# Window attention and a routed convolution and frequency block over sixteen images

A Trainium2 kernel in raw Bass, and a series of changes to it. Each change is traced through the code, then its result is given.

The kernel runs a windowed attention block on image `i` while a convolution and frequency block works on image `n`, one image behind. Each compute engine issues `swin_only(0)`, then fifteen bodies `both(n, n + 1)`, then `conv_only(IMAGES - 1)`. Attention goes through eight window pairs: `scores` on the tensor engine, `bias_max` and `row_sums` on the vector engine, `exponent` and copies on the scalar engine, and `less_max` and `normalise` on GpSimd, with `score` and `prob` held in rotating slots. The convolution taps accumulate in `hv` and `py`, and the pyramid parts borrow `kC`, `nC` and a piece of `k_heads`. Cumulative semaphores, whose thresholds are computed from `n`, `i` and `j`, order the engines, and drains order dependent steps within one engine.

## The inputs

The reference program's inputs, by name, type and shape:

~~~text
x: float32 [16, 128, 32, 32]
L0_conv_ln1_g: float32 [128]
L0_conv_ln1_b: float32 [128]
L0_conv_qkv_w: float32 [384, 128]
L0_conv_qkv_b: float32 [384]
L0_conv_proj_w: float32 [128, 128]
L0_conv_proj_b: float32 [128]
L0_conv_rpb_table: float32 [225, 8]
L0_conv_ln2_g: float32 [128]
L0_conv_ln2_b: float32 [128]
L0_conv_w1: float32 [512, 128]
L0_conv_b1: float32 [512]
L0_conv_w2: float32 [128, 512]
L0_conv_b2: float32 [128]
L0_conv_rpi: int32 [64, 64]
L1_conv_in_w: float32 [128, 128, 1, 1]
L1_conv_in_b: float32 [128]
L1_conv_out_w: float32 [128, 128, 1, 1]
L1_conv_out_b: float32 [128]
L1_conv_dilh_w: float32 [128, 1, 1, 7]
L1_conv_dilv_w: float32 [128, 1, 7, 1]
L1_conv_pyr_w: float32 [4, 32, 4, 3, 3]
L1_conv_pyr_b: float32 [4, 32]
L1_conv_fuse_w: float32 [128, 1, 1, 1]
L1_conv_fuse_b: float32 [128]
L1_conv_dw11_w: float32 [128, 1, 1, 1]
L1_conv_dw11_b: float32 [128]
L1_conv_cr_w: float32 [3, 128, 1, 3, 3]
L1_conv_cr_b: float32 [3, 128]
L1_conv_batt_w1: float32 [16, 128, 1, 1]
L1_conv_batt_b1: float32 [16]
L1_conv_batt_w2: float32 [5, 16, 1, 1]
L1_conv_batt_b2: float32 [5]
L1_conv_conv_w: float32 [128, 128, 1, 1]
L1_conv_conv_b: float32 [128]
L1_conv_fac_w: float32 [128, 128, 1, 1]
L1_conv_fac_b: float32 [128]
L1_conv_fgm_w1: float32 [128, 128, 1, 1]
L1_conv_fgm_b1: float32 [128]
L1_conv_fgm_w2: float32 [128, 128, 1, 1]
L1_conv_fgm_b2: float32 [128]
L1_conv_fgm_alpha: float32 [128, 1, 1]
L1_conv_fgm_beta: float32 [128, 1, 1]
L1_conv_fgm_boost: float32 [128, 1, 1]
L1_conv_vis_w: float32 [1, 128, 3, 3]
L1_conv_vis_b: float32 [1]
L1_conv_base_weights: float32 [5]
~~~

## The kernel

This version passes the check below. Parts that the changes do not touch are left out, as marked.

~~~python
from contextlib import ExitStack
import numpy as np
import concourse.bass as bass
from concourse import mybir
F32 = mybir.dt.float32
I32 = mybir.dt.int32
ALU = mybir.AluOpType
ACT = mybir.ActivationFunctionType
AX = mybir.AxisListType
IMAGES, C, SIDE = 16, 128, 32
TOK = SIDE * SIDE
P = 128
CH = TOK // P
HALF = TOK // 2
WS, HEADS = 8, 8
WT = WS * WS
HD = C // HEADS
WIN = TOK // WT
PAIRS = WIN // 2
HP = HEADS // 2
FF = 512
FC = FF // P
LN_EPS = 1e-5
DILS = (1, 6, 12, 20)
PAD = max(DILS)
SP = SIDE + 2 * PAD
S1 = SIDE + 2
AXIS_DIL, AXIS_TAPS = 11, 7
REL = (2 * WS - 1) ** 2
BATT = C // 8
ROUTES = 5
# ... lines 32 to 37 left out
COLS, NCOLS = layout(
# ... lines 39 to 42 left out
ROWS, NROWS = layout(("proj_b", C), ("fgm_b1", C), ("fgm_b2", C), ("boost", C), ("batt_b2", ROUTES),
                     ("base", ROUTES))
MATS, NMATS = layout(
# ... lines 46 to 48 left out
CONS, NCONS = layout(
# ... lines 50 to 107 left out
def swin_conv_kernel(nc, x, cols, rows, mats, cons, rel_index, out):
    with ExitStack() as ctx:
        def sb(name, *free, dt=F32):
            return ctx.enter_context(nc.sbuf_tensor(name, [P, *free], dt))
        def sem(name):
            return ctx.enter_context(nc.semaphore(name))
# ... lines 114 to 118 left out
        def col(name, k=0):
            return cols_sb[:, COLS[name][0] + k:COLS[name][0] + k + 1]
# ... lines 121 to 137 left out
        two_b1 = sb("two_b1", P)
        rel_bias = sb("rel_bias", HEADS * WT)
        boost = sb("boost", CH, C)
        base = sb("base", ROUTES)
# ... lines 142 to 146 left out
        xT = sb("xT", CH, C)
        x1T = xT
        resT = sb("resT", CH, C)
        nT = sb("nT", CH, C)
        nC = sb("nC", TOK)
        qC, kC = sb("qC", TOK), sb("kC", TOK)
        k_heads = sb("k_heads", WIN, HEADS, WT)
        hidden = k_heads[:, 0:8].rearrange("p a h k -> p (a h k)").rearrange("p (f t) -> p f t", f=FC)
        v_pair = sb("v_pair", WIN, HP, 2, HD)
        score = sb("score", 3, HEADS, WT)
        prob = sb("prob", 2, HEADS * WT)
        probT = sb("probT", 2, HP, P)
        stats, mv = sb("stats", CH, 6), sb("mv", CH, 2)
        std, rstd = sb("std", CH), sb("rstd", CH)
        row_max, row_sum, row_inv = sb("row_max", 3, HEADS), sb("row_sum", 3, HEADS), sb("row_inv", 3, HEADS)
        parts = (kC, nC, kC, nC, kC, k_heads[:, 14:16].rearrange("p w h k -> p (w h k)"), kC,
                 k_heads[:, 14:16].rearrange("p w h k -> p (w h k)"), kC)
        xm = sb("xm", TOK)
        act = sb("act", SP, SP)
        hor, ver, pyr = sb("hor", S1, S1), sb("ver", S1, S1), sb("pyr", S1, S1)
        hv, py = sb("hv", SIDE, SIDE), sb("py", SIDE, SIDE)
        xs = sb("xs", TOK)
        xe, xo = sb("xe", TOK), sb("xo", TOK)
        fft = sb("fft", 4, TOK)
# ... lines 171 to 183 left out
        bank = [ctx.enter_context(nc.psum_tensor(f"bank{i}", [P, HALF], F32)) for i in range(8)]
# ... lines 185 to 291 left out
        hv_sb = sem("hv_sb")
        py_sb = sem("py_sb")
        part_sb = sem("part_sb")
        part_added = sem("part_added")
# ... lines 296 to 300 left out
        def grid(ap):
            return ap.rearrange("p (h w) -> p h w", w=SIDE)
# ... lines 303 to 305 left out
            return ap[:, 256 * a:256 * a + 256].rearrange("p (b r s) -> p b r s", b=4, r=WS)
        xs_hw = xs.rearrange("p (w h) -> p h w", w=SIDE)
        act_in = act[:, PAD:PAD + SIDE, PAD:PAD + SIDE]
        DVE_HEADS, ACT_HEADS = range(0, 5), range(5, HEADS)
        def head_mask(h):
            at = CONS["head_mask"][0] + h
            return cons_sb[:, at:at + 1]
        block = ctx.enter_context(nc.Block())
        LOADS = 5
        PYR_TAPS = (0, 0, 2, 3, 4, 4, 5, 6, 7, 9)
        SLOT_TAPS = (1, 2, 4, 6, 7, 8, 9, 10, 11)
        @block.sync
        def _(sp):
            sp.dma_start(cons_sb[:], cons).then_inc(loaded, 16)
            sp.dma_start(mats_sb[:], mats).then_inc(loaded, 16)
            sp.dma_start(cols_sb[:], cols).then_inc(loaded, 16)
            sp.dma_start(rows_sb[:], rows.broadcast_to([P, NROWS])).then_inc(loaded, 16)
            sp.dma_start(k_heads[:, 0:8].rearrange("p a h k -> p (a h k)").bitcast(I32),
                         rel_index.broadcast_to([P, WT * WT])).then_inc(loaded, 16)
            sp.dma_start(x_in[:], x[0]).then_inc(x_loaded, 16)
            def load(i):
# ... lines 327 to 331 left out
            load(1)
            with sp.Fori(0, IMAGES - 2) as n:
                load(n + 2)
                store(n)
            store(IMAGES - 2)
            store(IMAGES - 1)
            sp.wait_ge(stored, 16 * IMAGES)
        @block.tensor
        def _(pe):
# ... lines 341 to 350 left out
            oh = [k_heads[:, 8:16].rearrange("p a h k -> p (a h k)"), fft[:].rearrange("p a t -> p (a t)")]
            rel_bank = bank[2].rearrange("p (h k) -> p h k", h=HEADS)
            pe.wait_ge(onehot_ready, 2)
            for key in range(WT):
                for w in range(2):
                    for c in range(2):
                        last = pe.matmul(rel_bank[64 * w:64 * w + 64, :, key], oh[c][:, key * WT:(key + 1) * WT],
                                         table[:, c], start=(c == 0), stop=(c == 1))
            last.then_inc(rel_ps, 1)
# ... lines 360 to 401 left out
            def scores(i, j):
                if j == 0:
                    pe.wait_ge(kh_dve, i + 1)
                    pe.wait_ge(kh_act, i + 1)
                    pe.wait_ge(q_sb, 2 * i + 2)
                if j < 2:
                    pe.wait_ge(k_sb, 2 * i + j + 1)
                else:
                    pe.wait_ge(s_biased, 8 * i + j - 1)
                for e in range(2):
                    w = 2 * j + e
                    last = pe.matmul(bank[2 + j % 2][64 * e:64 * e + 64, :], qC[:, w * WT:(w + 1) * WT],
                                     k_heads[:, w].rearrange("p h k -> p (h k)"), start=True, stop=True)
                last.then_inc(s_ps, 1)
            def prob_transposes(i, j):
                pe.wait_ge(p_sb, 8 * i + j + 1)
                if j == 0:
                    pe.wait_ge(v_sb, 2 * i + 2)
                else:
                    pe.wait_ge(pT_sb, 8 * i + j)
                for g in range(HP):
                    last = pe.transpose(bank[0][:, g * P:(g + 1) * P], prob[:, j % 2, g * P:(g + 1) * P], ident)
                last.then_inc(pT_ps, 1)
            def values(i, j):
                pe.wait_ge(pT_sb, 8 * i + j + 1)
                if j == 4:
                    pe.wait_ge(o_sb, 2 * i + 1)
                for e in range(2):
                    w = 2 * j + e
                    for g in range(HP):
                        last = pe.matmul(bank[1][32 * g:32 * g + 32, (w % 8) * WT:(w % 8 + 1) * WT],
                                         v_pair[:, w, g].rearrange("p e d -> p (e d)"),
                                         probT[:, j % 2, g, e * WT:(e + 1) * WT], start=True, stop=True)
                last.then_inc(o_ps, 1)
            def project(i, k):
                pe.wait_ge(o_sb, 2 * i + k + 1)
                pe.wait_ge(s_biased, 8 * i + 7 + k)
                multiply4(bank[2 + k], attn_out, k, w_proj).then_inc(proj_ps, 1)
# ... lines 440 to 503 left out
            def edge_spread(n):
# ... lines 505 to 508 left out
                for k in range(2):
# ... lines 510 to 512 left out
                    last.then_inc(eb_ps, 1)
            def pyramid(n, k, taps):
                pe.wait_ge(act_sb, 2 * n + 2)
                for t in taps:
# ... lines 517 to 575 left out
            def last_odd(n):
                for k in range(2):
                    pe.wait_ge(to_sb, 2 * n + k + 1)
                    multiply4(bank[4 + k], fd, k, con("idft_h")).then_inc(bo_ps, 1)
            def out_conv(n):
                for k in range(2):
                    pe.wait_ge(relu_sb, n + 1)
                    pe.wait_ge(be_sb, 2 * n + k + 1)
                    pe.matmul(bank[6 + k][:], mat("out"), relu[:, HALF * k:HALF * k + HALF],
                              start=True, stop=True).then_inc(out_ps, 1)
            def conv_early(n, j):
                if j == 0:
                    pyramid(n, 1, range(0, 4))
                elif j == 1:
                    pyramid(n, 1, range(4, 9))
                elif j == 2:
                    dft_rows(n)
                elif j == 3:
                    r_even(n)
                elif j == 4:
                    r_odd(n)
                elif j == 6:
                    inverse_odd(n)
                elif j == 7:
                    turn_odd(n)
            def conv_late(n, j):
                if j == 1:
                    x2_conv(n)
                elif j == 2:
                    turn_spectrum(n)
                elif j == 3:
                    dft_columns(n)
                elif j == 5:
                    inverse_even(n)
                elif j == 6:
                    turn_even(n)
                elif j == 7:
                    last_even(n)
            def swin_only(i):
                x_transposes(i)
                n_transposes(i)
                queries_keys(i)
                v(i)
                scores(i, 0)
                scores(i, 1)
                for j in range(PAIRS):
                    if j + 2 < PAIRS:
                        scores(i, j + 2)
                    prob_transposes(i, j)
                    values(i, j)
                project(i, 0)
                project(i, 1)
                n2_transposes(i, 0)
                mlp(i)
            def both(n, i):
                in_conv(n)
                x_transposes(i)
                edge_conv(n)
                gap_products(n)
                pyramid(n, 0, range(0, 3))
                n_transposes(i)
                mid_products(n)
                queries_keys(i)
                edge_spread(n)
                v(i)
                scores(i, 0)
                scores(i, 1)
                pyramid(n, 0, range(3, 9))
                for j in range(PAIRS):
                    if j == PAIRS - 1:
                        project(i, 0)
                    if j + 2 < PAIRS:
                        scores(i, j + 2)
                    conv_early(n, j)
                    prob_transposes(i, j)
                    conv_late(n, j)
                    values(i, j)
                last_odd(n)
                project(i, 1)
                n2_transposes(i, 0)
                mlp(i)
                out_conv(n)
            def conv_only(n):
                in_conv(n)
                edge_conv(n)
                gap_products(n)
                pyramid(n, 0, range(0, 9))
                mid_products(n)
                edge_spread(n)
                for j in range(PAIRS):
                    conv_early(n, j)
                    conv_late(n, j)
                last_odd(n)
                out_conv(n)
            swin_only(0)
            with pe.Fori(0, IMAGES - 1) as n:
                both(n, n + 1)
            conv_only(IMAGES - 1)
        @block.vector
        def _(dve):
            dve.memset(ones[:], 1.0)
            dve.memset(eps[:], LN_EPS)
            dve.memset(cut_bias[:], 1.3)
            dve.memset(y_out[:, P:2 * P], 0.0)
            dve.wait_ge(loaded, 16 * LOADS)
            index = k_heads[:, 0:8].rearrange("p a h k -> p (a h k)").bitcast(I32)
            oh = [k_heads[:, 8:16].rearrange("p a h k -> p (a h k)"), fft[:].rearrange("p a t -> p (a t)")]
            for c in range(2):
                at = CONS["iota"][0] + c
                dve.tensor_scalar(oh[c], index, cons_sb[:, at:at + 1], None, ALU.is_equal)\
                   .then_inc(onehot_ready, 1)
            dve.tensor_copy(w_vis[:], mat("vis").unsqueeze(2).broadcast_to([P, 9, 32]))
            dve.tensor_scalar(fuse_bias[:], col("pyr_b"), col("fuse_w"), col("fuse_b"), ALU.mult, ALU.add)
            dve.tensor_scalar(two_b1[:], row("fgm_b1"), 2.0, None, ALU.mult)
            dve.tensor_scalar(dc_b2[:], row("fgm_b2"), float(TOK), None, ALU.mult)
            for g in range(CH):
                at = CONS["high"][0] + g
                dve.tensor_scalar(boost[:, g], row("boost"), cons_sb[:, at:at + 1], 1.0, ALU.mult, ALU.add)
            dve.tensor_reduce(tiny[:, 0:1], row("base"), AX.X, ALU.max)
            dve.drain()
            dve.tensor_scalar(base[:], row("base"), tiny[:, 0:1], None, ALU.subtract).then_inc(setup_z, 1)
            dve.wait_ge(fold_ps, 1)
            scale = float(HD) ** -0.5
# ... lines 699 to 709 left out
            dve.wait_ge(setup_exp, 1)
            dve.tensor_reduce(tiny[:, 1:2], base[:], AX.X, ALU.add)
            dve.drain()
            dve.reciprocal(tiny[:, 2:3], tiny[:, 1:2])
            dve.drain()
            dve.tensor_scalar(base[:], base[:], tiny[:, 2:3], None, ALU.mult)
            dve.wait_ge(shift_ps, 1)
            dve.tensor_tensor(proj_shift[:], bank[1][:, 0:P], row("proj_b"), ALU.add)
            dve.wait_ge(rel_ps, 1)
            dve.tensor_copy(rel_bias[:], bank[2][:])
            dve.drain()
            dve.sem_inc(setup_dve, 1)
# ... lines 722 to 728 left out
            def normalise(source, done, chunks=range(CH)):
                part = slice(chunks[0], chunks[-1] + 1)
                dve.reciprocal(rstd[:, part], std[:, part])
                dve.drain()
                for c in chunks:
                    last = dve.tensor_scalar(nT[:, c], source[:, c], mv[:, c, 0:1], rstd[:, c:c + 1],
                                             ALU.subtract, ALU.mult)
                    if c % 4 == 3:
                        last.then_inc(done, 1)
            def norm1_stats(i):
                dve.wait_ge(xT_sb, 2 * i + 2)
                norm_stats(lambda c: xT[:, c], ln1_var)
            def norm1(i):
                dve.wait_ge(ln1_std, i + 1)
                dve.wait_ge(xT_sb, 2 * i + 2)
                dve.wait_ge(n2T_ps, 2 * i)
                normalise(xT, nT_sb)
# ... lines 746 to 751 left out
            def key_heads(i):
                dve.drain()
                dve.wait_ge(down_ps, 2 * i)
                for h in DVE_HEADS:
                    last = dve.tensor_scalar(k_heads[:, :, h], kC.rearrange("p (w k) -> p w k", w=WIN),
                                             head_mask(h), None, ALU.mult)
                last.then_inc(kh_dve, 1)
            def bias_max(i, j):
                dve.wait_ge(s_ps, 8 * i + j + 1)
                if j >= 3:
                    dve.wait_ge(p_sb, 8 * i + j - 2)
                dve.tensor_tensor(score[:, j % 3].rearrange("p h k -> p (h k)"), bank[2 + j % 2][:], rel_bias[:],
                                  ALU.add).then_inc(s_biased, 1)
                dve.drain()
                dve.tensor_reduce(row_max[:, j % 3], score[:, j % 3], AX.X, ALU.max).then_inc(s_max, 1)
            def row_sums(i, j):
                dve.wait_ge(s_exp, 8 * i + j + 1)
                dve.tensor_reduce(row_sum[:, j % 3], score[:, j % 3], AX.X, ALU.add)
                dve.drain()
                dve.reciprocal(row_inv[:, j % 3], row_sum[:, j % 3]).then_inc(s_inv, 1)
            def residual_stats(i, k):
                dve.wait_ge(proj_ps, 2 * i + k + 1)
                dve.wait_ge(res_sb, i + 1)
                dve.tensor_tensor(x1T[:, 4 * k:4 * k + 4].rearrange("p c d -> p (c d)"), bank[2 + k][:],
                                  resT[:, 4 * k:4 * k + 4].rearrange("p c d -> p (c d)"), ALU.add)\
                   .then_inc(x1_sb, 1)
                dve.drain()
                norm_stats(lambda c: x1T[:, c], ln2_var, range(4 * k, 4 * k + 4))
            def norm2(i, k):
# ... lines 781 to 794 left out
            def attention_vectors(n):
# ... lines 796 to 798 left out
                dve.tensor_scalar(vec[0:BATT, 4:5], bank[6][0:BATT, 1:2], col("batt_b1")[0:BATT], 0.0,
                                  ALU.add, ALU.max)
                dve.drain()
                dve.tensor_scalar(vec[:, 2:3], vec[:, 1:2], -1.0, None, ALU.mult)
                dve.tensor_scalar(batt_wide[0:BATT], ones[0:BATT], vec[0:BATT, 4:5], None, ALU.mult)
                dve.drain()
                dve.tensor_tensor(vec[:, 3:4], vec[:, 1:2], vec[:, 2:3], ALU.max)
                dve.drain()
                dve.tensor_scalar(vec[:, 5:6], sums[:, 2:3], vec[:, 3:4], 1.0 / TOK, ALU.mult, ALU.mult)\
# ... lines 808 to 823 left out
            def route_weights(n):
                dve.wait_ge(route_f, n + 1)
                dve.tensor_reduce(vec[:, 8:9], route[:, 1], AX.X, ALU.add)
                dve.drain()
                dve.reciprocal(vec[:, 9:10], vec[:, 8:9])
                dve.drain()
                cw = route[:, 3]
                dve.tensor_scalar(cw, route[:, 1], vec[:, 9:10], None, ALU.mult)
                dve.drain()
                dve.wait_ge(py_sb, n)
                at = COLS["cr_w"][0]
                dve.tensor_tensor(cr_scaled[:], cols_sb[:, at:at + 27].rearrange("p (a t) -> p a t", a=3),
                                  cw[:, 0:3].unsqueeze(2).broadcast_to([P, 3, 9]), ALU.mult)
                at = COLS["cr_b"][0]
                dve.tensor_tensor(cr_bias[:], cols_sb[:, at:at + 3], cw[:, 0:3], ALU.mult)
# ... lines 839 to 843 left out
                dve.tensor_tensor(mix[:, 4:5], cr_bias[:, 0:1], cr_bias[:, 1:2], ALU.add).then_inc(cw_sb, 1)
            def taps(n, which):
                for t in which:
                    a, k = divmod(t, 9)
                    src = (hor, ver)[a][:, k // 3:k // 3 + SIDE, k % 3:k % 3 + SIDE]
                    dve.drain()
                    if t == 9:
                        dve.wait_ge(axis_sb, 2 * n + 2)
                    if t == 0:
                        dve.wait_ge(axis_sb, 2 * n + 1)
                        dve.wait_ge(relu_sb, n)
                        last = dve.tensor_scalar(hv[:], src, cr_scaled[:, a, k:k + 1], mix[:, 4:5], ALU.mult, ALU.add)
                    else:
                        last = dve.scalar_tensor_tensor(hv[:], src, cr_scaled[:, a, k:k + 1], hv[:], ALU.mult,
                                                        ALU.add)
                    if t == 17:
                        last.then_inc(hv_sb, 1)
            def boosted(n):
                for k in range(2):
                    dve.wait_ge(w_ps, 2 * n + k + 1)
                    dve.wait_ge(t_ps, 2 * n + 2)
                    last = dve.tensor_tensor(fb[:, HALF * k:HALF * k + HALF], bank[6 + k][:],
                                             boost[:, 4 * k:4 * k + 4].rearrange("p g c -> p (g c)"), ALU.mult)
                last.then_inc(w_sb, 1)
                dve.drain()
                dve.tensor_tensor(fb[0:1, 0:C], fb[0:1, 0:C], dc_b2[0:1], ALU.add).then_inc(w_sb, 1)
            def odd_product(n):
                dve.drain()
                for k in range(2):
                    h = slice(HALF * k, HALF * k + HALF)
                    dve.wait_ge(r2_ps, 2 * n + k + 1)
                    dve.tensor_tensor(fd[:, h], bank[4 + k][:], fb[:, h], ALU.mult).then_inc(go_sb, 1)
            def mix_input(n):
                dve.wait_ge(abs_sb, n + 1)
                dve.scalar_tensor_tensor(grid(xm[:]), act_in, mix[:, 0:1], grid(xm[:]), ALU.mult, ALU.add)
                dve.drain()
                dve.scalar_tensor_tensor(grid(xm[:]), xs_hw, mix[:, 3:4], grid(xm[:]), ALU.mult, ALU.add)\
                   .then_inc(xm_mixed, 1)
            def mixture(n):
                dve.wait_ge(gated_sb, n + 1)
                dve.wait_ge(mag_sb, n + 1)
                dve.scalar_tensor_tensor(hv[:], grid(fa), mix[:, 2:3], hv[:], ALU.mult, ALU.add)\
                   .then_inc(mixed_sb, 1)
            def conv_slot(n, j):
                if j == 4:
                    boosted(n)
                    odd_product(n)
                taps(n, range(SLOT_TAPS[j], SLOT_TAPS[j + 1]))
            def swin_only(i):
                norm1_stats(i)
                norm1(i)
                keys(i)
                key_heads(i)
                bias_max(i, 0)
                bias_max(i, 1)
                for j in range(PAIRS):
                    row_sums(i, j)
                    if j + 2 < PAIRS:
                        bias_max(i, j + 2)
                residual_stats(i, 0)
                norm2(i, 0)
                residual_stats(i, 1)
                norm2(i, 1)
                swin_out(i, 0)
                swin_out(i, 1)
            def both(n, i):
                gap(n)
                norm1_stats(i)
                attention_vectors(n)
                norm1(i)
                scaled_input(n)
                keys(i)
                key_heads(i)
                route_logits(n)
                route_weights(n)
                mix_input(n)
                taps(n, range(0, SLOT_TAPS[0]))
                bias_max(i, 0)
                bias_max(i, 1)
                for j in range(PAIRS):
                    row_sums(i, j)
                    if j + 2 < PAIRS:
                        bias_max(i, j + 2)
                    conv_slot(n, j)
                residual_stats(i, 0)
                norm2(i, 0)
                residual_stats(i, 1)
                norm2(i, 1)
                taps(n, range(SLOT_TAPS[PAIRS], 18))
                swin_out(i, 0)
                mixture(n)
                swin_out(i, 1)
            def conv_only(n):
                gap(n)
                attention_vectors(n)
                scaled_input(n)
                route_logits(n)
                route_weights(n)
                mix_input(n)
                taps(n, range(0, SLOT_TAPS[0]))
                for j in range(PAIRS):
                    conv_slot(n, j)
                taps(n, range(SLOT_TAPS[PAIRS], 18))
                mixture(n)
            swin_only(0)
            with dve.Fori(0, IMAGES - 1) as n:
                both(n, n + 1)
            conv_only(IMAGES - 1)
        @block.scalar
        def _(act_):
            act_.wait_ge(setup_z, 1)
            act_.activation(base[:], base[:], ACT.Exp).then_inc(setup_exp, 1)
            act_.wait_ge(setup_dve, 1)
            act_.wait_ge(zeroed, 1)
            def to_windows(i):
# ... lines 959 to 976 left out
            def copy(dst, src):
                return act_.activation(dst, src, ACT.Copy)
            def half(ap, k):
                return ap[:, HALF * k:HALF * k + HALF]
            def n_copy(i):
                for k in range(2):
                    act_.wait_ge(nT_ps, 2 * i + k + 1)
                    copy(half(nC, k), bank[2 + k][:]).then_inc(nC_sb, 1)
            def n2_copy(i, k):
                act_.wait_ge(n2T_ps, 2 * i + k + 1)
                copy(half(nC, k), bank[k][:]).then_inc(n2C_sb, 1)
            def queries(i):
                for k in range(2):
                    act_.wait_ge(q_ps, 2 * i + k + 1)
                    act_.activation(qC[:, HALF * k:HALF * k + HALF], bank[k][:], ACT.Identity, bias=fold_b[:, 0:1])\
                        .then_inc(q_sb, 1)
            def key_heads(i):
                act_.wait_ge(k_sb, 2 * i + 2)
                act_.wait_ge(down_ps, 2 * i)
                for h in ACT_HEADS:
# ... lines 997 to 1000 left out
                for k in range(2):
                    act_.wait_ge(v_ps, 2 * i + k + 1)
                    for e in range(2):
                        dst = v_pair[64 * e:64 * e + 64, 8 * k:8 * k + 8, :, e].rearrange("p w g d -> p (w g) d")
                        src = bank[k][64 * e:64 * e + 64, :].rearrange("p (w d) -> p w d", d=HD)
                        last = act_.activation(dst, src, ACT.Copy)
                    last.then_inc(v_sb, 1)
            def exponent(i, j):
                act_.wait_ge(s_sub, 8 * i + j + 1)
                act_.activation(score[:, j % 3].rearrange("p h k -> p (h k)"),
                                score[:, j % 3].rearrange("p h k -> p (h k)"), ACT.Exp).then_inc(s_exp, 1)
            def prob_copy(i, j):
                act_.wait_ge(pT_ps, 8 * i + j + 1)
                act_.activation(probT[:, j % 2].rearrange("p g t -> p (g t)"), bank[0][:], ACT.Copy)\
                    .then_inc(pT_sb, 1)
            def attention_copy(i, k):
                act_.wait_ge(o_ps, 8 * i + 4 * k + 4)
                act_.activation(attn_out[:, HALF * k:HALF * k + HALF], bank[1][:], ACT.Copy).then_inc(o_sb, 1)
            def mlp_gelu(i):
                act_.activation(first_gelu[:], ones[:, 0:1], ACT.Gelu)
# ... lines 1021 to 1042 left out
            def route_exponent(n):
                act_.wait_ge(route_d, n + 1)
                act_.activation(route[:, 1], route[:, 0], ACT.Exp).then_inc(route_f, 1)
            def edge_copy(n):
                for k in range(2):
# ... lines 1048 to 1055 left out
            def pyr_copy(n, k):
                act_.wait_ge(pyr_ps, 2 * n + k + 1)
                act_.wait_ge(py_sb, n)
                act_.activation(pyr[:, 1 + 16 * k:17 + 16 * k, 1:1 + SIDE],
                                bank[4 + k].rearrange("p (h w) -> p h w", w=SIDE), ACT.Identity, bias=fuse_bias[:],
# ... lines 1061 to 1125 left out
            def rectify(n):
                act_.wait_ge(mixed_sb, n + 1)
                act_.activation(grid(relu), hv[:], ACT.Relu, bias=mix[:, 1:2]).then_inc(relu_sb, 1)
            def out_copy(n):
                for k in range(2):
                    act_.wait_ge(out_ps, 2 * n + k + 1)
                    act_.wait_ge(stored, 16 * n)
                    act_.activation(y_out[:, HALF * k:HALF * k + HALF], bank[6 + k][:], ACT.Identity,
                                    bias=col("out_b")).then_inc(out_sb, 1)
            def conv_early(n, j):
                if j == 0:
                    pyr_copy(n, 0)
                elif j == 2:
                    row_spectrum_copy(n)
                elif j == 3:
                    r_even_copy(n)
                elif j == 6:
                    inverse_odd_copy(n)
                elif j == 7:
                    turn_odd_copy(n)
            def conv_late(n, j):
                if j == 1:
                    pyr_copy(n, 1)
                    x2_copy(n)
                elif j == 2:
                    spectrum_turn_copy(n)
                elif j == 3:
                    edge_cuts(n)
                elif j == 5:
                    inverse_even_copy(n)
                elif j == 6:
                    turn_even_copy(n)
                elif j == 7:
                    square_even(n)
# ... lines 1160 to 1162 left out
            def swin_only(i):
                to_windows(i)
                x_copy(i)
                deviation1(i)
                n_copy(i)
                queries(i)
                key_heads(i)
                v_copy(i)
                exponent(i, 0)
                exponent(i, 1)
                for j in range(PAIRS):
                    prob_copy(i, j)
                    if j + 2 < PAIRS:
                        exponent(i, j + 2)
                    if j == 4:
                        attention_copy(i, 0)
                deviation2(i, 0)
                attention_copy(i, 1)
                n2_copy(i, 0)
                deviation2(i, 1)
                n2_copy(i, 1)
                mlp_gelu(i)
            def both(n, i):
                to_windows(i)
                in_gelu(n)
                magnitudes(n)
                x_copy(i)
                deviation1(i)
                n_copy(i)
                edge_sigmoid(n)
                route_sigmoid(n)
                queries(i)
                key_heads(i)
                route_exponent(n)
                v_copy(i)
                edge_copy(n)
                exponent(i, 0)
                exponent(i, 1)
                for j in range(PAIRS):
                    conv_early(n, j)
                    prob_copy(i, j)
                    if j == 4:
                        attention_copy(i, 0)
                    conv_late(n, j)
                    if j + 2 < PAIRS:
                        exponent(i, j + 2)
                    pyr_taps(n, j)
                deviation2(i, 0)
                attention_copy(i, 1)
                n2_copy(i, 0)
                square_odd(n)
                deviation2(i, 1)
                pyr_taps(n, PAIRS)
                n2_copy(i, 1)
                magnitude(n)
                mlp_gelu(i)
                rectify(n)
                out_copy(n)
            def conv_only(n):
                in_gelu(n)
                magnitudes(n)
                edge_sigmoid(n)
                route_sigmoid(n)
                route_exponent(n)
                edge_copy(n)
                for j in range(PAIRS):
                    conv_early(n, j)
                    conv_late(n, j)
                    pyr_taps(n, j)
                pyr_taps(n, PAIRS)
                square_odd(n)
                magnitude(n)
                rectify(n)
                out_copy(n)
            swin_only(0)
            with act_.Fori(0, IMAGES - 1) as n:
                both(n, n + 1)
            conv_only(IMAGES - 1)
        @block.gpsimd
        def _(pool):
            pool.memset(act[:], 0.0)
            for padded in (hor, ver, pyr):
                pool.memset(padded[:], 0.0)
            pool.memset(v_pair[:], 0.0)
            pool.drain()
            pool.sem_inc(zeroed, 1)
            pool.wait_ge(setup_dve, 1)
            def residual_in(i):
                pool.wait_ge(xT_sb, 2 * i + 2)
                pool.sem_inc(pool_turns)
                pool.wait_ge(x1_sb, 2 * i)
                pool.sem_inc(pool_turns)
                pool.tensor_tensor(resT[:], xT[:], proj_shift[:].unsqueeze(1).broadcast_to([P, CH, C]), ALU.add)\
                    .then_inc(res_sb, 1)
            def less_max(i, j):
                pool.wait_ge(s_max, 8 * i + j + 1)
                pool.sem_inc(pool_turns)
                pool.tensor_tensor(score[:, j % 3], score[:, j % 3],
                                   row_max[:, j % 3].unsqueeze(2).broadcast_to([P, HEADS, WT]), ALU.subtract)\
                    .then_inc(s_sub, 1)
            def normalise(i, j):
                pool.wait_ge(s_inv, 8 * i + j + 1)
                pool.sem_inc(pool_turns)
                if j >= 2:
                    pool.wait_ge(pT_ps, 8 * i + j - 1)
                    pool.sem_inc(pool_turns)
                pool.tensor_tensor(prob[:, j % 2].rearrange("p (h k) -> p h k", h=HEADS), score[:, j % 3],
                                   row_inv[:, j % 3].unsqueeze(2).broadcast_to([P, HEADS, WT]), ALU.mult)\
                    .then_inc(p_sb, 1)
            mid = AXIS_TAPS // 2
            OFFSETS = [0] + [AXIS_DIL * (t - mid) for t in range(AXIS_TAPS)
                             if t != mid and abs(AXIS_DIL * (t - mid)) < SIDE]
            def axis_conv(n, a, offsets):
                dst, name = ((hor, "dilh"), (ver, "dilv"))[a]
                body = dst[:, 1:1 + SIDE, 1:1 + SIDE]
                for off in offsets:
                    weight = col(name, off // AXIS_DIL + mid)
                    if off == 0:
                        pool.wait_ge(act_sb, 2 * n + 2)
                        pool.sem_inc(pool_turns)
                        pool.wait_ge(hv_sb, n)
                        pool.sem_inc(pool_turns)
                        pool.tensor_scalar(body, act_in, weight, 1.0, ALU.mult, ALU.mult)
                        continue
                    lo, hi = max(0, -off), min(SIDE, SIDE - off)
                    if a == 0:
                        part = (slice(None), slice(None), slice(lo, hi))
                        of = act_in[:, :, lo + off:hi + off]
                    else:
                        part = (slice(None), slice(lo, hi))
                        of = act_in[:, lo + off:hi + off]
                    pool.drain()
                    pool.tensor_scalar(axis_part[part], of, weight, 1.0, ALU.mult, ALU.mult)
                    pool.drain()
                    last = pool.tensor_tensor(body[part], body[part], axis_part[part], ALU.add)
                    if off == OFFSETS[-1]:
                        last.then_inc(axis_sb, 1)
            def mirrored(dst, op):
                d = dst.rearrange("p (a r k) -> p a r k", a=16, r=2)
                rows_, back, two = xs_hw[:, 1:16], xs_hw[:, 31:16:-1], xs_hw[:, 0:17:16]
                pool.tensor_tensor(d[:, 1:16, :, 1:32], rows_[:, :, 1:32].unsqueeze(2).broadcast_to([P, 15, 2, 31]),
                                   back[:, :, 31:0:-1].unsqueeze(2).broadcast_to([P, 15, 2, 31]), op)
                pool.tensor_tensor(d[:, 1:16, :, 0], rows_[:, :, 0:1].broadcast_to([P, 15, 2]),
                                   back[:, :, 0:1].broadcast_to([P, 15, 2]), op)
                m = d[:, 0, :, 2:32].rearrange("p r (m u) -> p r m u", u=2)
                pool.tensor_tensor(m, two[:, :, 1:16].unsqueeze(3).broadcast_to([P, 2, 15, 2]),
                                   two[:, :, 31:16:-1].unsqueeze(3).broadcast_to([P, 2, 15, 2]), op)
                return pool.tensor_tensor(d[:, 0, :, 0:2], two[:, :, 0:17:16], two[:, :, 0:17:16], op)
            def even_odd(n):
# ... lines 1312 to 1315 left out
                mirrored(xe[:], ALU.add).then_inc(xe_sb, 1)
                mirrored(xo[:], ALU.subtract).then_inc(xo_sb, 1)
            def even_bias(n):
                pool.wait_ge(r1_sb, 2 * n + 2)
                pool.sem_inc(pool_turns)
                f = fc.rearrange("p (g c) -> p g c", g=CH)
                pool.tensor_tensor(f, f, two_b1[:].unsqueeze(1).broadcast_to([P, CH, C]), ALU.add)
            def even_product(n):
                pool.wait_ge(w_sb, 2 * n + 2)
                pool.sem_inc(pool_turns)
                pool.drain()
                pool.tensor_tensor(fc, fc, fb, ALU.mult).then_inc(ge_sb, 1)
            def add_part(n, k):
                pool.drain()
                pool.wait_ge(part_sb, 9 * n + k + 1)
                pool.sem_inc(pool_turns)
                pool.tensor_tensor(py[:], py[:], grid(parts[k][:, 0:TOK]), ALU.add).then_inc(part_added, 1)
                if k == 8:
                    pool.drain()
                    pool.sem_inc(py_sb, 1)
            def gate_pyramid(n):
                pool.wait_ge(cut_sb, n + 1)
                pool.sem_inc(pool_turns)
                pool.wait_ge(xm_mixed, n + 1)
                pool.sem_inc(pool_turns)
                pool.tensor_tensor(py[:], py[:], edge_cut[:], ALU.mult)
                pool.drain()
                pool.tensor_tensor(py[:], py[:], grid(xm[:]), ALU.add).then_inc(pyramid_gated, 1)
            def gate_axes(n):
                pool.wait_ge(hv_sb, n + 1)
                pool.sem_inc(pool_turns)
                pool.wait_ge(edge_sb, 2 * n + 2)
                pool.sem_inc(pool_turns)
                pool.tensor_tensor(hv[:], hv[:], edge[:], ALU.mult)
                pool.drain()
                pool.tensor_tensor(hv[:], hv[:], py[:], ALU.add).then_inc(gated_sb, 1)
            def square_sum(n):
                pool.wait_ge(be_sb, 2 * n + 2)
                pool.sem_inc(pool_turns)
                pool.wait_ge(bo_sb, 2 * n + 2)
                pool.sem_inc(pool_turns)
                pool.tensor_tensor(fa, fa, fb, ALU.add).then_inc(sq_sb, 1)
            def swin_only(i):
                residual_in(i)
                less_max(i, 0)
                less_max(i, 1)
                for j in range(PAIRS):
                    normalise(i, j)
                    if j + 2 < PAIRS:
                        less_max(i, j + 2)
            def both(n, i):
                residual_in(i)
                axis_conv(n, 0, OFFSETS)
                even_odd(n)
                axis_conv(n, 1, OFFSETS[:2])
                less_max(i, 0)
                less_max(i, 1)
                for j in range(PAIRS):
                    normalise(i, j)
                    if j + 2 < PAIRS:
                        less_max(i, j + 2)
                    if j < 3:
                        axis_conv(n, 1, OFFSETS[2 + j:3 + j])
                    if j == 4:
                        even_bias(n)
                        even_product(n)
                    elif j >= 2:
                        add_part(n, (1, 2, 0, 3, 4, 5)[j - 2])
                add_part(n, 6)
                square_sum(n)
                add_part(n, 7)
                add_part(n, 8)
                gate_pyramid(n)
                gate_axes(n)
            def conv_only(n):
                axis_conv(n, 0, OFFSETS)
                even_odd(n)
                axis_conv(n, 1, OFFSETS)
                add_part(n, 1)
                add_part(n, 2)
                even_bias(n)
                even_product(n)
                for k in range(3, 9):
                    add_part(n, k)
                gate_pyramid(n)
                square_sum(n)
                gate_axes(n)
            swin_only(0)
            with pool.Fori(0, IMAGES - 1) as n:
                both(n, n + 1)
            conv_only(IMAGES - 1)
def kernel(**inputs):
    import concourse.bacc as bacc
    from concourse.bass_utils import run_bass_kernel_spmd
    a = {k: np.asarray(v) for k, v in inputs.items()}
    swin = {k[8:]: v for k, v in a.items() if k.startswith("L0_conv_")}
    conv = {k[8:]: v for k, v in a.items() if k.startswith("L1_conv_")}
    cols = np.zeros((P, NCOLS), np.float32)
# ... lines 1414 to 1424 left out
    for name in ("in_b", "out_b", "fac_b", "conv_b", "fuse_w", "fuse_b", "cr_b"):
        put(name, conv[name].T if name == "cr_b" else conv[name])
    put("alpha", conv["fgm_alpha"])
    put("beta", conv["fgm_beta"])
# ... lines 1429 to 1442 left out
    batt2[:BATT] = conv["batt_w2"].reshape(ROUTES, BATT).T
    table = np.zeros((2 * P, HEADS), np.float32)
    table[:REL] = swin["rpb_table"]
    mats = np.concatenate([
# ... lines 1447 to 1461 left out
    args = [nc.dram_tensor(k, v.shape, mybir.dt.from_np(v.dtype), kind="ExternalInput").ap()
            for k, v in arrays.items()]
    args.append(nc.dram_tensor("out_dram", (IMAGES, C, TOK), F32, kind="ExternalOutput").ap())
# ... lines 1465 to 1469 left out
~~~

## The check

Each version is built for the chip and then run in the instruction-level simulator with its race detector on. The run must end, and the outputs must be finite and agree with the reference within bounds. A version can fail by a data race (a PSUM bank conflict among them), a semaphore race, a deadlock, NaN or inf, wrong values, a read of memory that it has not written, or a refusal by the build. The simulator fills memory that was never written with NaN and refuses most reads of bytes that still belong to an earlier tile.

## Change 1, to the kernel above

This one passes the check and is taken as given; a later change starts from it.

~~~diff
--- before.py
+++ after.py
@@ -153,12 +153,12 @@
         k_heads = sb("k_heads", WIN, HEADS, WT)
         hidden = k_heads[:, 0:8].rearrange("p a h k -> p (a h k)").rearrange("p (f t) -> p f t", f=FC)
         v_pair = sb("v_pair", WIN, HP, 2, HD)
-        score = sb("score", 3, HEADS, WT)
+        score = sb("score", 2, HEADS, WT)
         prob = sb("prob", 2, HEADS * WT)
         probT = sb("probT", 2, HP, P)
         stats, mv = sb("stats", CH, 6), sb("mv", CH, 2)
         std, rstd = sb("std", CH), sb("rstd", CH)
-        row_max, row_sum, row_inv = sb("row_max", 3, HEADS), sb("row_sum", 3, HEADS), sb("row_inv", 3, HEADS)
+        row_max, row_sum, row_inv = sb("row_max", 2, HEADS), sb("row_sum", 2, HEADS), sb("row_inv", 2, HEADS)
         parts = (kC, nC, kC, nC, kC, k_heads[:, 14:16].rearrange("p w h k -> p (w h k)"), kC,
                  k_heads[:, 14:16].rearrange("p w h k -> p (w h k)"), kC)
         xm = sb("xm", TOK)
@@ -644,10 +644,10 @@
                 for j in range(PAIRS):
                     if j == PAIRS - 1:
                         project(i, 0)
+                    conv_early(n, j)
+                    prob_transposes(i, j)
                     if j + 2 < PAIRS:
                         scores(i, j + 2)
-                    conv_early(n, j)
-                    prob_transposes(i, j)
                     conv_late(n, j)
                     values(i, j)
                 last_odd(n)
@@ -758,17 +758,17 @@
                 last.then_inc(kh_dve, 1)
             def bias_max(i, j):
                 dve.wait_ge(s_ps, 8 * i + j + 1)
-                if j >= 3:
-                    dve.wait_ge(p_sb, 8 * i + j - 2)
-                dve.tensor_tensor(score[:, j % 3].rearrange("p h k -> p (h k)"), bank[2 + j % 2][:], rel_bias[:],
+                if j >= 2:
+                    dve.wait_ge(p_sb, 8 * i + j - 1)
+                dve.tensor_tensor(score[:, j % 2].rearrange("p h k -> p (h k)"), bank[2 + j % 2][:], rel_bias[:],
                                   ALU.add).then_inc(s_biased, 1)
                 dve.drain()
-                dve.tensor_reduce(row_max[:, j % 3], score[:, j % 3], AX.X, ALU.max).then_inc(s_max, 1)
+                dve.tensor_reduce(row_max[:, j % 2], score[:, j % 2], AX.X, ALU.max).then_inc(s_max, 1)
             def row_sums(i, j):
                 dve.wait_ge(s_exp, 8 * i + j + 1)
-                dve.tensor_reduce(row_sum[:, j % 3], score[:, j % 3], AX.X, ALU.add)
-                dve.drain()
-                dve.reciprocal(row_inv[:, j % 3], row_sum[:, j % 3]).then_inc(s_inv, 1)
+                dve.tensor_reduce(row_sum[:, j % 2], score[:, j % 2], AX.X, ALU.add)
+                dve.drain()
+                dve.reciprocal(row_inv[:, j % 2], row_sum[:, j % 2]).then_inc(s_inv, 1)
             def residual_stats(i, k):
                 dve.wait_ge(proj_ps, 2 * i + k + 1)
                 dve.wait_ge(res_sb, i + 1)
@@ -888,7 +888,7 @@
                 if j == 4:
                     boosted(n)
                     odd_product(n)
-                taps(n, range(SLOT_TAPS[j], SLOT_TAPS[j + 1]))
+                taps(n, range(SLOT_TAPS[j] + 1, SLOT_TAPS[j + 1]))
             def swin_only(i):
                 norm1_stats(i)
                 norm1(i)
@@ -922,6 +922,7 @@
                 bias_max(i, 1)
                 for j in range(PAIRS):
                     row_sums(i, j)
+                    taps(n, range(SLOT_TAPS[j], SLOT_TAPS[j] + 1))
                     if j + 2 < PAIRS:
                         bias_max(i, j + 2)
                     conv_slot(n, j)
@@ -942,6 +943,7 @@
                 mix_input(n)
                 taps(n, range(0, SLOT_TAPS[0]))
                 for j in range(PAIRS):
+                    taps(n, range(SLOT_TAPS[j], SLOT_TAPS[j] + 1))
                     conv_slot(n, j)
                 taps(n, range(SLOT_TAPS[PAIRS], 18))
                 mixture(n)
@@ -1007,8 +1009,8 @@
                     last.then_inc(v_sb, 1)
             def exponent(i, j):
                 act_.wait_ge(s_sub, 8 * i + j + 1)
-                act_.activation(score[:, j % 3].rearrange("p h k -> p (h k)"),
-                                score[:, j % 3].rearrange("p h k -> p (h k)"), ACT.Exp).then_inc(s_exp, 1)
+                act_.activation(score[:, j % 2].rearrange("p h k -> p (h k)"),
+                                score[:, j % 2].rearrange("p h k -> p (h k)"), ACT.Exp).then_inc(s_exp, 1)
             def prob_copy(i, j):
                 act_.wait_ge(pT_ps, 8 * i + j + 1)
                 act_.activation(probT[:, j % 2].rearrange("p g t -> p (g t)"), bank[0][:], ACT.Copy)\
@@ -1257,8 +1259,8 @@
             def less_max(i, j):
                 pool.wait_ge(s_max, 8 * i + j + 1)
                 pool.sem_inc(pool_turns)
-                pool.tensor_tensor(score[:, j % 3], score[:, j % 3],
-                                   row_max[:, j % 3].unsqueeze(2).broadcast_to([P, HEADS, WT]), ALU.subtract)\
+                pool.tensor_tensor(score[:, j % 2], score[:, j % 2],
+                                   row_max[:, j % 2].unsqueeze(2).broadcast_to([P, HEADS, WT]), ALU.subtract)\
                     .then_inc(s_sub, 1)
             def normalise(i, j):
                 pool.wait_ge(s_inv, 8 * i + j + 1)
@@ -1266,8 +1268,8 @@
                 if j >= 2:
                     pool.wait_ge(pT_ps, 8 * i + j - 1)
                     pool.sem_inc(pool_turns)
-                pool.tensor_tensor(prob[:, j % 2].rearrange("p (h k) -> p h k", h=HEADS), score[:, j % 3],
-                                   row_inv[:, j % 3].unsqueeze(2).broadcast_to([P, HEADS, WT]), ALU.mult)\
+                pool.tensor_tensor(prob[:, j % 2].rearrange("p (h k) -> p h k", h=HEADS), score[:, j % 2],
+                                   row_inv[:, j % 2].unsqueeze(2).broadcast_to([P, HEADS, WT]), ALU.mult)\
                     .then_inc(p_sb, 1)
             mid = AXIS_TAPS // 2
             OFFSETS = [0] + [AXIS_DIL * (t - mid) for t in range(AXIS_TAPS)
@@ -1376,16 +1378,15 @@
                         less_max(i, j + 2)
                     if j < 3:
                         axis_conv(n, 1, OFFSETS[2 + j:3 + j])
-                    if j == 4:
+                    elif j == 4:
                         even_bias(n)
                         even_product(n)
-                    elif j >= 2:
-                        add_part(n, (1, 2, 0, 3, 4, 5)[j - 2])
-                add_part(n, 6)
+                    else:
+                        add_part(n, (1, 0, 2, 3, 4)[j - 3])
+                for k in range(5, 9):
+                    add_part(n, k)
+                gate_pyramid(n)
                 square_sum(n)
-                add_part(n, 7)
-                add_part(n, 8)
-                gate_pyramid(n)
                 gate_axes(n)
             def conv_only(n):
                 axis_conv(n, 0, OFFSETS)
~~~

## Change 2, on top of change 1

~~~diff
--- before.py
+++ after.py
@@ -312,7 +312,7 @@
             return cons_sb[:, at:at + 1]
         block = ctx.enter_context(nc.Block())
         LOADS = 5
-        PYR_TAPS = (0, 0, 2, 3, 4, 4, 5, 6, 7, 9)
+        PYR_TAPS = (0, 0, 2, 3, 3, 4, 5, 5, 6, 9)
         SLOT_TAPS = (1, 2, 4, 6, 7, 8, 9, 10, 11)
         @block.sync
         def _(sp):
@@ -619,9 +619,9 @@
                 scores(i, 0)
                 scores(i, 1)
                 for j in range(PAIRS):
+                    prob_transposes(i, j)
                     if j + 2 < PAIRS:
                         scores(i, j + 2)
-                    prob_transposes(i, j)
                     values(i, j)
                 project(i, 0)
                 project(i, 1)
~~~

The change shifts several pyramid taps to later slots through `PYR_TAPS` and puts `prob_transposes` before `scores` in the tensor engine's `swin_only`. Two things are to be checked: whether `add_part` has finished reading part 3 from `nC` before `n2_copy` overwrites it, and whether `scores(i, j + 2)` can follow `prob_transposes(i, j)` without a circular wait through `p_sb` and `s_ps`.

`PYR_TAPS` holds ten bounds for the nine `pyr_taps` calls, so tap 3 moves to slot 4, tap 5 moves to slot 7, and tap 6 joins taps 7 and 8 in the last call. GpSimd reads part 3 in `add_part(n, 3)` at `j` equal to 6, then issues `normalise(i, 7)`. On the scalar engine `prob_copy(i, 7)` waits for `pT_ps`, which `prob_transposes(i, 7)` raises after `p_sb` from that `normalise`; `n2_copy(i, 0)` comes later in the same queue. Each GpSimd core finishes its share of one instruction before the next (the Trainium skill, GPSIMD Engine Reference), so part 3 has been read. Parts 1 and 3 are the only ones in `nC`.

In `swin_only`, `prob_transposes(i, j)` needs `normalise(i, j)`, hence `row_sums(i, j)`, `exponent(i, j)` and `scores(i, j)`, which the tensor engine issued two pairs earlier or ahead of the loop. None of these needs `scores(i, j + 2)`. The vector engine issues `bias_max(i, j + 2)`, the consumer of that `s_ps` count, after `row_sums(i, j)`. The chain runs forward.

Verdict: it passes the check.

Result: the version passed the check.

## Change 3, to the kernel above

~~~diff
--- before.py
+++ after.py
@@ -668,7 +668,8 @@
                 last_odd(n)
                 out_conv(n)
             swin_only(0)
-            with pe.Fori(0, IMAGES - 1) as n:
+            both(0, 1)
+            with pe.Fori(1, IMAGES - 1) as n:
                 both(n, n + 1)
             conv_only(IMAGES - 1)
         @block.vector
@@ -1235,7 +1236,8 @@
                 rectify(n)
                 out_copy(n)
             swin_only(0)
-            with act_.Fori(0, IMAGES - 1) as n:
+            both(0, 1)
+            with act_.Fori(1, IMAGES - 1) as n:
                 both(n, n + 1)
             conv_only(IMAGES - 1)
         @block.gpsimd
~~~

The change issues `both(0, 1)` as straight-line code on the tensor and scalar engines and starts their loops at 1, leaving the vector and GpSimd loops as they were. Two things are to be checked: whether the peeled body and the shortened loop give the same wait thresholds and increments as before, and whether no ordering between consecutive bodies rested on the old loop boundary.

`Fori(1, IMAGES - 1)` runs `n` from 1 to 14 and `both(0, 1)` supplies 0, so fifteen bodies still precede `conv_only(15)`. Thresholds are computed from `n` and `i`: in the peeled body `scores(1, 2)` waits for `s_biased` at 9 and `prob_copy(1, 0)` for `pT_ps` at 9, the numbers that a register `n` of 0 yields. Each body adds eight to `s_ps` and `pT_ps` after the eight of `swin_only(0)`, so the vector and GpSimd loops meet the same counts.

At the new boundary, `scores(2, 0)` overwrites `bank[2]`, which `residual_stats(1, 0)` reads; its wait for `kh_dve` at 3 names `key_heads(2)`, which the vector engine issues later and opens with `dve.drain()`. `v_copy(2)` and `prob_copy(2, 0)` overwrite `v_pair` and `probT`, which `values` of image 1 reads; the scalar queue has already passed `attention_copy(1, 1)`, which waits for `o_ps` at 16. `rectify(1)` overwrites `relu` behind `out_copy(0)`, which waited for `out_conv(0)`. Semaphores inside the bodies carry all of these orders.

Verdict: it passes the check.

Result: the version passed the check.

## Change 4, on top of change 2

~~~diff
--- before.py
+++ after.py
@@ -922,7 +922,6 @@
                 bias_max(i, 1)
                 for j in range(PAIRS):
                     row_sums(i, j)
-                    taps(n, range(SLOT_TAPS[j], SLOT_TAPS[j] + 1))
                     if j + 2 < PAIRS:
                         bias_max(i, j + 2)
                     conv_slot(n, j)
~~~

The change removes from the vector engine's `both` the call that issues tap `SLOT_TAPS[j]` between `row_sums` and `bias_max`. Two things are to be checked: whether the remaining `taps` calls in `both` still add each of the eighteen taps into `hv` exactly once, and whether the second `axis_sb` wait, placed at tap 9, still precedes every read of `ver`.

In the version it starts from, `conv_slot` issues `range(SLOT_TAPS[j] + 1, SLOT_TAPS[j + 1])` and leaves tap `SLOT_TAPS[j]` to the call removed here. For `j` from 0 to 7 those taps are 1, 2, 4, 6, 7, 8, 9 and 10. What `both` still issues is tap 0, taps 3 and 5 from slots 1 and 2, and taps 11 to 17: ten of eighteen. `hv` lacks six of the nine `hor` terms and two of the nine `ver` terms.

Tap 9 takes the second `axis_sb` wait with it. The first read of `ver` is now tap 11, issued after `residual_stats(i, 1)`, whose `proj_ps` wait reaches back through `project`, `attention_copy` and `prob_transposes(i, 7)` to `normalise(i, 7)`. GpSimd issued the last `axis_conv` offset at `j` equal to 2, and each of its cores works in order, so that read is ordered. Tap 17 still raises `hv_sb`, so every engine proceeds. `mixture` and `rectify` use an incomplete `hv` for images 0 to 14, and those outputs are wrong.

Verdict: it gives wrong values.

Result: the version gave wrong values.

~~~text
output 0 (16, 128, 32, 32): relative error 2.329e-01 (under 2e-2 is asked for); farthest at (12, 13, 25, 3): 0.29072391986846924 for 5.042086124420166
~~~
